# A change to a kernel

A Trainium2 kernel in raw Bass. Each change is traced through the code before it is run; then its result is given, and at the end why.

## The inputs

From the reference program:

~~~python
kernel_name = 'mk_sandwich_d1_jaxref_r8_4e9f6f'
~~~

The reference program's inputs, by name, type and shape:

~~~text
L0_attn_x: float32 [8, 256, 256]
L0_attn_w_down_q: float32 [192, 256]
L0_attn_b_down_q: float32 [192]
L0_attn_w_up_q: float32 [256, 192]
L0_attn_b_up_q: float32 [256]
L0_attn_w_down_kv: float32 [64, 256]
L0_attn_b_down_kv: float32 [64]
L0_attn_w_up_k: float32 [256, 64]
L0_attn_b_up_k: float32 [256]
L0_attn_w_up_v: float32 [256, 64]
L0_attn_b_up_v: float32 [256]
L0_attn_wq_r: float32 [256, 192]
L0_attn_bq_r: float32 [256]
L0_attn_wk_r: float32 [256, 64]
L0_attn_bk_r: float32 [256]
L0_attn_wo: float32 [256, 256]
L0_attn_bo: float32 [256]
L0_ffn_router_w: float32 [8, 256]
L0_ffn_gate_up_proj: float32 [8, 256, 1024]
L0_ffn_down_proj: float32 [8, 512, 256]
L0_ffn_shared_gate_w: float32 [256, 512]
L0_ffn_shared_up_w: float32 [256, 512]
L0_ffn_shared_down_w: float32 [512, 256]
~~~

## The kernel

This version passes the check below. Parts that the changes do not touch are left out, as marked.

~~~python
from contextlib import ExitStack
import numpy as np
import concourse.bass as bass
from concourse import mybir
F32 = mybir.dt.float32
BF16 = mybir.dt.bfloat16
I32 = mybir.dt.int32
ALU = mybir.AluOpType
ACT = mybir.ActivationFunctionType
AX = mybir.AxisListType
ds = bass.ds
P = 128
B, S, D = 8, 256, 256
NH, HD = 16, 16
DQ, DKV = 192, 64
E, I = 8, 512
NT = B * S // P
TB = S // P
KT = D // P
NR = NT + E - 1
HALF = NT // 2
EPS = 1e-5
SCALE = 1.0 / float(np.sqrt(HD))
NPART = 3
K_SLOTS = (0, 0, 0, 1, 1, 2)
Q_SLOTS = (0, 1, 2, 0, 1, 0)
NSLOT = len(K_SLOTS)
ROWS = NSLOT * HD
MROWS = ROWS + NPART
HT = P // HD
WLEN = KT * 2 * I + (I // P) * D
C_ID, C_TRI, C_COS, C_SIN = 0, 128, 256, 512
C_DESC, C_TILE, C_LE, C_NUM = 768, 776, 792, 856
C_END = C_NUM + NR
def head_minor(a):
    return np.moveaxis(a.reshape(*a.shape[:-1], -1, HT, HD), -1, -2).reshape(a.shape)
# ... lines 37 to 53 left out
    t[:, C_NUM:C_NUM + NR] = np.arange(NR)
    return t
def program(nc, x, const, w_down, w_q, w_kv, w_out, w_router, bias_col, bias_v, bias_o,
            gate_up, down, sh_gate, sh_up, sh_down, out):
    x_tok = nc.dram_tensor("x_tok", [NT * P, D], F32, kind="Internal").ap()
    x_exp = nc.dram_tensor("x_exp", [NR * P, D], F32, kind="Internal").ap()
    y_tok = nc.dram_tensor("y_tok", [NT * P, D], F32, kind="Internal").ap()
    y_exp = nc.dram_tensor("y_exp", [NR * P, D], F32, kind="Internal").ap()
    with ExitStack() as ctx:
        def sb(name, shape, dt=F32):
            return ctx.enter_context(nc.sbuf_tensor(name, shape, dt))
        def sem(name):
            return ctx.enter_context(nc.semaphore(name))
        wall = sb("wall", [P, E + 1, WLEN])
        x_sb = sb("x_sb", [P, NT, D])
# ... lines 69 to 104 left out
        stats = {n: sb(f"stats_{n}", [P, TB, 6]) for n in ("in", "at", "ff")}
        mv = {n: sb(f"mv_{n}", [P, TB, 2]) for n in ("in", "at", "ff")}
        mv2 = sb("mv2", [P, NT, 2])
        var = {n: sb(f"var_{n}", [P, TB]) for n in ("in", "at", "ff")}
# ... lines 109 to 127 left out
        pos_i = sb("pos_i", [P, NT], I32)
        pos_cur = sb("pos_cur", [P, 2], I32)
        ffn = stacks[:, :, :, :, :].rearrange("p a b h c -> p (a b h c)").bitcast(F32)
        xl = ffn[:, 0:512].rearrange("p (n c) -> p n c", n=2)
        xT = ffn[:, 512:768]
        sg = ffn[:, 1024:1536]
        hid = ffn[:, 1536:2048]
        hT = ffn[:, 2048:2560]
        ys = ffn[:, 2560:3072].rearrange("p (n c) -> p n c", n=2)
        routed = ffn[:, 3072:3584].rearrange("p (n c) -> p n c", n=2)
        shared = ffn[:, 3584:4096].rearrange("p (n c) -> p n c", n=2)
        z_sb = ffn[:, 4096:4608].rearrange("p (n c) -> p n c", n=2)
        mv_f = ffn[:, 4608:4612].rearrange("p (n c) -> p n c", n=2)
        rstd_f = ffn[:, 4612:4614]
        xr = pv[:, :].rearrange("p (n c) -> p n c", n=NT)
        bank = [ctx.enter_context(nc.psum_tensor(f"bank{i}", [P, 512], F32)) for i in range(8)]
        st_bank, sm_bank, av_bank, w0, w1, w2 = bank[0:2], bank[2:4], bank[4], bank[5], bank[6], bank[7]
        def two(t):
            return t[:, :].rearrange("p (a c) -> p a c", a=2)
        names = """passed x0_in x_in attn_w const_in
            xn_ready xnT_ps xnT_sb ct_ps ct_sb k0_ps q0_ps kr_sb qr_sb k_swap q_swap k_mul q_mul k_rot
            q_rot k0_done q0_done qk1_ps qk1_sb v_ps v_ready kh qh k_res q_res km qm kl ql stacked
            sm_ps sm_max m_parts mT_ps mT_sb m_rows0 m_rows1 st_ready exp_done av_done o_copied
            avT_ps rec_ready a_ready aT_ps aT_sb wo_ps y_ready yn_ready x1_ready mv2_kept xn2_ready xn2_out
            xn2T_ps xn2T_sb rt_ps logits_sb setup_pool setup_dve bias_sum id_ready
            in_stats in_aggr in_var in_rstd at_stats at_aggr at_var at_rstd
            ff_stats ff_aggr ff_var ff_rstd out_stats out_aggr out_var out_rstd
            w_in w67_in zeroed
            rt rt_exp oh_ready rank_ps pos_ready xr_ready scattered0
            xl_in0 xl_in1 xT_ps xT_sb g_ps u_ps sg_sb h_sb hT_ps hT_sb y_ps ys_sb y_out0 y_out1
            idx_ready gathered0 gathered1 sh_in0 sh_in1 z_ready zn_ready fin_ready out_done0 out_done1""".split()
        sm = {n: sem(n) for n in names}
        def counted(value):
            return not isinstance(value, int) or value > 0
        block = ctx.enter_context(nc.Block())
        STEPS = {h: [] for h in range(NH)}
        for h, step in ((0, "A_xnT"), (1, "m1_here"), (1, "A_ct"), (2, "A_k0"), (3, "A_q0"), (4, "A_qk1"), (5, "A_v"),
# ... lines 165 to 167 left out
        SM_AT = {9: (0, 2), 10: (2, 4), 11: (4, 6), 12: (6, 8), 13: (8, 11), 14: (11, 14), 15: (14, 16)}
        def run_slot(b, par, head, steps, first=False, last=False):
            for h in range(NH):
# ... lines 171 to 181 left out
                if h in SM_AT and not last:
                    for u in range(*SM_AT[h]):
                        steps["SM"](b + 1, 1 - par, u)
        def run_attention(eng, head, steps, tail):
            for step in ("A_xnT", "A_ct", "A_k0", "A_q0", "A_qk1", "A_v"):
                steps[step](0, 0)
# ... lines 188 to 198 left out
            tail()
        def nothing(*_):
            return None
        ALL = ("A_xnT", "A_ct", "A_k0", "A_q0", "A_qk1", "A_v", "D_avT0", "D_avT1", "D_aT", "D_wo",
               "D_xn2T", "D_router", "m", "SM")
        LAST = NT + NR - 1
        R0, B0 = HALF, HALF + NR
        def rows_of(tensors, seq, kind):
            n = {"A": seq, "R": seq - R0, "B": seq + HALF - B0}[kind]
            return tensors[kind == "R"][ds(P * n, P), :]
        def run_ffn(eng, front, body, final=nothing):
            front(0, 0, 0, "A")
            for c in range(2):
                body(c, 0, c, "A", "A")
            with eng.Fori(1, (HALF - 2) // 2) as i:
                for c in range(2):
                    body(2 * i + c, i, c, "A", "A")
            for s in (HALF - 2, HALF - 1):
                body(s, s // 2, s % 2, "A", "A" if s < HALF - 1 else "R")
            with eng.Fori(0, (NR - 1) // 2) as i:
                for c in range(2):
                    body(2 * i + R0 + c, i + R0 // 2, c, "R", "R")
            body(B0 - 1, (B0 - 1) // 2, (B0 - 1) % 2, "R", "B")
            for c in range(2):
                body(B0 + c, (B0 + c) // 2, (B0 + c) % 2, "B", "B")
                final(c, 0, c)
            with eng.Fori(1, (HALF - 2) // 2) as i:
                for c in range(2):
                    body(2 * i + B0 + c, i + (B0 + c) // 2, (B0 + c) % 2, "B", "B")
                    final(2 * i + c, i, c)
            body(LAST - 1, (LAST - 1) // 2, (LAST - 1) % 2, "B", "B")
            final(HALF - 2, (HALF - 2) // 2, 0)
            body(LAST, LAST // 2, LAST % 2, "B", None)
            final(HALF - 1, (HALF - 1) // 2, 1)
            with eng.Fori(0, (NT - HALF) // 2) as i:
                for c in range(2):
                    final(2 * i + HALF + c, i + HALF // 2, c)
        @block.sync
        def _(sp):
            x_t = x.rearrange("(n p) d -> p n d", p=P)
            sp.dma_start(x_sb[:, 0:TB, :], x_t[:, 0:TB, :]).then_inc(sm["x0_in"], 16)
            sp.dma_start(cst[:, :], const).then_inc(sm["const_in"], 16)
            loads = ((wd_sb[:, :, :], w_down.rearrange("(k p) n -> p k n", p=P)),
# ... lines 242 to 249 left out
            for dst, src in loads:
                sp.dma_start(dst, src).then_inc(sm["attn_w"], 16)
            sp.dma_start(x_sb[:, TB:NT, :], x_t[:, TB:NT, :]).then_inc(sm["x_in"], 16)
            def stack(b, par):
                if counted(NH * (b - 1)):
                    sp.wait_ge(sm["st_ready"], NH * (b - 1))
                    sp.sem_inc(sm["passed"], 1)
# ... lines 257 to 268 left out
            def m_rows(b, par, half):
                sp.wait_ge(sm["mT_sb"], 2 * b + half + 1)
                sp.dma_start(stacks[ROWS:MROWS, par, 0, 8 * half:8 * half + 8, :],
                             mT[:, :]).then_inc(sm[f"m_rows{half}"], 16)
            def xn2_store(b, par):
                sp.wait_ge(sm["xn2_ready"], TB * (b + 1))
                sp.dma_start(x_tok[ds(S * b, S), :].rearrange("(t p) d -> p t d", p=P),
                             xn2[:, :, :]).then_inc(sm["xn2_out"], 16)
            def weights(e, sig="w_in"):
                one = wall[:, ds(e, 1), :].rearrange("p e w -> p (e w)")
                sp.dma_start(one[:, 0:KT * 2 * I].rearrange("p (k f) -> p k f", k=KT),
                             gate_up[ds(D * e, D), :].rearrange("(k p) f -> p k f", p=P)
                             ).then_inc(sm[sig], 16)
                sp.dma_start(one[:, KT * 2 * I:WLEN].rearrange("p (k n) -> p k n", n=D),
                             down[ds(I * e, I), :].rearrange("(k p) n -> p k n", p=P)
                             ).then_inc(sm[sig], 16)
            def head(b, par, h, first):
                if h == NH - 1 and first:
                    sp.wait_ge(sm["setup_pool"], 1)
                    sp.dma_start(x_exp.rearrange("(n p) d -> p n d", p=P),
                                 zero[:, :].unsqueeze(1).to_broadcast([P, NR, D])).then_inc(sm["zeroed"], 16)
                if h == NH - 2:
                    if isinstance(b, int) and b == B - 1:
# ... lines 292 to 304 left out
            def tail():
                xn2_store(B - 1, 1)
                sp.wait_ge(sm["rt_ps"], B)
                sp.wait_ge(sm["xn2_out"], 16 * B)
                for e in (E - 2, E - 1):
                    weights(e, "w67_in")
            run_attention(sp, head, steps, tail)
            sp.wait_ge(sm["xn2_out"], 16 * B)
            def load(seq, n, p, kind):
                if counted(seq - 1):
                    sp.wait_ge(sm["xT_ps"], seq - 1)
                if kind == "R" and isinstance(seq, int) and seq == R0:
                    sp.wait_ge(sm["scattered0"], 16 * NT)
                sp.dma_start(xl[:, p, :], rows_of((x_tok, x_exp), seq, kind)).then_inc(sm[f"xl_in{p}"], 16)
            def body(seq, n, p, kind, then):
                if then:
                    load(seq + 1, n + p, 1 - p, then)
            def final(j, n, p):
                if counted(j - 1):
                    sp.wait_ge(sm["z_ready"], j - 1)
                sp.dma_start(shared[:, p, :], y_tok[ds(P * j, P), :]).then_inc(sm[f"sh_in{p}"], 16)
                sp.wait_ge(sm["fin_ready"], j + 1)
                sp.dma_start(out[ds(P * j, P), :], z_sb[:, p, :]).then_inc(sm[f"out_done{p}"], 16)
            def final_gated(j, n, p):
                if isinstance(j, int) and j == HALF - 1:
                    final(j, n, p)
                    if counted(16 * ((LAST + 2) // 2)):
                        sp.wait_ge(sm["y_out0"], 16 * ((LAST + 2) // 2))
                    sp.wait_ge(sm["y_out1"], 16 * ((LAST + 1) // 2))
                else:
                    final(j, n, p)
            run_ffn(sp, load, body, final_gated)
            sp.wait_ge(sm["out_done0"], 16 * NT // 2)
            sp.wait_ge(sm["out_done1"], 16 * NT // 2)
        @block.gpsimd
        def _(pool):
            pool.memset(zero[:, :], 0.0).then_inc(sm["setup_pool"], 1)
            pool.memset(neg_half[:, :], -0.5).then_inc(sm["setup_pool"], 1)
            pool.wait_ge(sm["setup_pool"], 2)
            def power(name, count, out_ap, in_ap, n):
                if counted(count):
                    pool.wait_ge(sm[f"{name}_var"], count)
                pool.tensor_tensor(out_ap, in_ap, neg_half[:, 0:1].to_broadcast([P, n]), ALU.pow
                                   ).then_inc(sm[f"{name}_rstd"], 1)
            def rotate(k, b):
                pool.wait_ge(sm[f"{k}_swap"], b + 1)
                pool.tensor_tensor(yr[k][:, :], yr[k][:, :], cst[:, C_COS:C_COS + S],
                                   ALU.mult).then_inc(sm[f"{k}_mul"], 1)
                pool.tensor_tensor(swp[k][:, :], swp[k][:, :], cst[:, C_SIN:C_SIN + S],
                                   ALU.mult).then_inc(sm[f"{k}_mul"], 1)
                pool.wait_ge(sm[f"{k}_mul"], 2 * b + 2)
                pool.tensor_tensor(yr[k][:, :], yr[k][:, :], swp[k][:, :], ALU.add
                                   ).then_inc(sm[f"{k}_rot"], 1)
            def split(k, b):
                pool.wait_ge(sm[f"{k}h"], b + 1)
                pool.tensor_tensor(full[k], full[k], parts[k][:, 0, :, :], ALU.subtract
                                   ).then_inc(sm[f"{k}_res"], 1)
                pool.wait_ge(sm[f"{k}m"], b + 1)
                pool.tensor_tensor(parts[k][:, 2, :, :], full[k], parts[k][:, 1, :, :], ALU.subtract
                                   ).then_inc(sm[f"{k}l"], 1)
# ... lines 365 to 368 left out
            def splits(b, par):
                split("k", b)
                split("q", b)
            steps["A_v"] = splits
            def d_wo(b, par):
                power("at", b + 1, rstd["at"][:, :], var["at"][:, :], TB)
                pool.wait_ge(sm["yn_ready"], TB * (b + 1))
                tile = x_sb[:, ds(TB * b, TB), :]
                pool.tensor_tensor(tile, tile, y_sb[:, :, :], ALU.add).then_inc(sm["x1_ready"], 1)
            steps["D_wo"] = d_wo
            steps["D_xn2T"] = lambda b, par: power("ff", b + 1, rstd2[:, ds(TB * b, TB)], var["ff"][:, :], TB)
            def tail():
                d_wo(B - 1, 1)
                steps["D_xn2T"](B - 1, 1)
            run_attention(pool, nothing, steps, tail)
            pool.wait_ge(sm["pos_ready"], 1)
            pool.wait_ge(sm["zeroed"], 16)
            for j in range(NT):
                pool.wait_ge(sm["xr_ready"], j + 1)
                pool.indirect_dma_start(
                    out=x_exp, out_offset=bass.IndirectOffsetOnAxis(ap=pos_i[:, j:j + 1], axis=0),
                    in_=xr[:, j, :], in_offset=None).then_inc(sm["scattered0"], 16)
            def final(j, n, p):
                if not (isinstance(n, int) and n == 0):
                    if counted(16 * n):
                        pool.wait_ge(sm[f"gathered{p}"], 16 * n)
                pool.tensor_copy(pos_cur[:, p:p + 1], pos_i[:, ds(j, 1)]).then_inc(sm["idx_ready"], 1)
                pool.wait_ge(sm["idx_ready"], j + 1)
                pool.sem_inc(sm["passed"], 1)
                if counted(j - 1):
                    pool.wait_ge(sm["z_ready"], j - 1)
                    pool.sem_inc(sm["passed"], 1)
                pool.indirect_dma_start(
                    out=routed[:, p, :], out_offset=None, in_=y_exp,
                    in_offset=bass.IndirectOffsetOnAxis(ap=pos_cur[:, p:p + 1], axis=0)).then_inc(sm[f"gathered{p}"], 16)
                pool.wait_ge(sm[f"gathered{p}"], 16 * (n + 1))
                pool.wait_ge(sm[f"sh_in{p}"], 16 * (n + 1))
                if counted(16 * n):
                    pool.wait_ge(sm[f"out_done{p}"], 16 * n)
                pool.tensor_tensor(z_sb[:, p, :], routed[:, p, :], shared[:, p, :], ALU.add
                                   ).then_inc(sm["z_ready"], 1)
                power("out", j + 1, rstd_f[:, p:p + 1], var["in"][:, p:p + 1], 1)
                pool.wait_ge(sm["zn_ready"], j + 1)
                pool.tensor_tensor(z_sb[:, p, :], z_sb[:, p, :],
                                   x_sb[:, ds(j, 1), :].rearrange("p a c -> p (a c)"), ALU.add
                                   ).then_inc(sm["fin_ready"], 1)
            pool.wait_ge(sm["y_out0"], 16 * ((B0 + 1) // 2))
            pool.wait_ge(sm["y_out1"], 16 * (B0 // 2))
            for c in range(2):
                final(c, 0, c)
            with pool.Fori(1, NT // 2) as i:
                for c in range(2):
                    final(2 * i + c, i, c)
        @block.scalar
        def _(act):
            def xnT_copy(b, par):
                act.wait_ge(sm["xnT_ps"], b + 1)
                act.activation(xnT, two(w0), ACT.Copy).then_inc(sm["xnT_sb"], 1)
            def ct_copy(b, par):
                if isinstance(b, int) and b == 0:
                    act.wait_ge(sm["bias_sum"], 1)
                act.wait_ge(sm["ct_ps"], b + 1)
                if counted(b):
                    act.wait_ge(sm["v_ps"], b)
                for m in range(2):
                    act.activation(ctT[:, m, :], two(w1)[:, m, :], ACT.Identity, bias=bcol[:, m:m + 1]
                                   ).then_inc(sm["ct_sb"], 1)
            def rope_copy(k, bank_, col):
                def f(b, par):
                    act.wait_ge(sm[f"{k}0_ps"], b + 1)
                    if counted(b):
                        act.wait_ge(sm[f"{k}0_done"], b)
                    act.activation(yr[k][:, :], two(bank_)[:, 1, :], ACT.Identity,
                                   bias=bcol[:, col:col + 1]).then_inc(sm[f"{k}r_sb"], 1)
                return f
            def qk1_copy(b, par):
                act.wait_ge(sm["qk1_ps"], b + 1)
                if counted(b):
                    act.wait_ge(sm["kl"], b)
                if counted(b):
                    act.wait_ge(sm["ql"], b)
                act.activation(kf[:, 1, :], two(w0)[:, 1, :], ACT.Identity, bias=bcol[:, 7:8]
                               ).then_inc(sm["qk1_sb"], 1)
                act.activation(qf[:, 1, :], two(w0)[:, 0, :], ACT.Identity, bias=bcol[:, 3:4]
                               ).then_inc(sm["qk1_sb"], 1)
            def high_mid(b, par):
                act.wait_ge(sm["qk1_sb"], 2 * b + 2)
                if counted(16 * 4 * NSLOT * b):
                    act.wait_ge(sm["stacked"], 16 * 4 * NSLOT * b)
                for k in ("k", "q"):
                    act.wait_ge(sm[f"{k}0_done"], b + 1)
                    act.activation(parts[k][:, 0, :, :], full[k], ACT.Copy).then_inc(sm[f"{k}h"], 1)
                for k in ("k", "q"):
                    act.wait_ge(sm[f"{k}_res"], b + 1)
                    act.activation(parts[k][:, 1, :, :], full[k], ACT.Copy).then_inc(sm[f"{k}m"], 1)
            def mT_copy(b, par, half):
                act.wait_ge(sm["mT_ps"], 2 * b + half + 1)
                if half:
                    act.wait_ge(sm["m_rows0"], 16 * (b + 1))
                else:
                    if counted(16 * b):
                        act.wait_ge(sm["m_rows1"], 16 * b)
                act.activation(mT[:, :], w2[:, 0:P].bitcast(BF16)[0:NPART * NH // 2, :], ACT.Copy
                               ).then_inc(sm["mT_sb"], 1)
            def o_copy(b, half):
                act.wait_ge(sm["av_done"], NH * b + 8 * half + 8)
                if counted(2 * b):
                    act.wait_ge(sm["avT_ps"], 2 * b)
                act.activation(o_sb[:, 2 * half:2 * half + 2, :], two(av_bank), ACT.Copy
                               ).then_inc(sm["o_copied"], 1)
            def head(b, par, h, first):
                act.wait_ge(sm["st_ready"], NH * b + h + 1)
                if counted(NH * b + h - 3):
                    act.wait_ge(sm["av_done"], NH * b + h - 3)
                act.activation(probs[:, h % 4, :], st_bank[h % 2][:, :], ACT.Exp, scale=SCALE
                               ).then_inc(sm["exp_done"], 1)
                if h == 0 and not first:
                    o_copy(b - 1, 1)
                if h == 8:
                    o_copy(b, 0)
# ... lines 489 to 496 left out
            def aT_copy(b, par):
                act.wait_ge(sm["aT_ps"], b + 1)
                if counted(b):
                    act.wait_ge(sm["wo_ps"], b)
                act.activation(aT[:, :, :], two(w2), ACT.Copy).then_inc(sm["aT_sb"], 1)
            def xn2T_copy(b, par):
                act.wait_ge(sm["xn2T_ps"], b + 1)
                if counted(b):
                    act.wait_ge(sm["rt_ps"], b)
                act.activation(xn2T[:, :, :], two(w2), ACT.Copy).then_inc(sm["xn2T_sb"], 1)
            steps["D_aT"] = aT_copy
            steps["D_xn2T"] = xn2T_copy
            def tail():
                o_copy(B - 1, 1)
                aT_copy(B - 1, 1)
                xn2T_copy(B - 1, 1)
            run_attention(act, head, steps, tail)
            act.wait_ge(sm["rt"], 1)
            act.activation(score[:, :], lmax[:, :], ACT.Exp, scale=-1.0).then_inc(sm["rt_exp"], 1)
            def front(seq, n, p, kind):
                act.wait_ge(sm["xT_ps"], seq + 1)
                act.activation(xT, bank[0][:, 0:KT * P], ACT.Copy).then_inc(sm["xT_sb"], 1)
                act.wait_ge(sm["g_ps"], seq + 1)
                act.activation(sg, bank[1][:, :], ACT.Silu).then_inc(sm["sg_sb"], 1)
            def body(seq, n, p, kind, then):
                if then:
                    front(seq + 1, n + p, 1 - p, then)
                act.wait_ge(sm["y_ps"], seq + 1)
                if counted(16 * n):
                    act.wait_ge(sm[f"y_out{p}"], 16 * n)
                act.activation(ys[:, p, :], bank[4][:, 0:D], ACT.Copy).then_inc(sm["ys_sb"], 1)
                act.wait_ge(sm["ys_sb"], seq + 1)
                act.dma_start(rows_of((y_tok, y_exp), seq, kind), ys[:, p, :]).then_inc(sm[f"y_out{p}"], 16)
            run_ffn(act, front, body)
        @block.vector
        def _(dve):
            dve.memset(ones_bf[:, :], 1.0).then_inc(sm["setup_dve"], 1)
            for par in range(2):
                dve.memset(v_aug[:, par, :, :, HD:2 * HD], 1.0).then_inc(sm["setup_dve"], 1)
# ... lines 536 to 539 left out
            def ln_head(name, b, tiles, stat, mean_var, var_ap, n):
                for t in range(n):
                    dve.bn_stats(stat[:, t, :], tiles(t)).then_inc(sm[f"{name}_stats"], 1)
                dve.wait_ge(sm[f"{name}_stats"], n * (b + 1))
                dve.sem_inc(sm["passed"], 1)
                for t in range(n):
                    dve.bn_aggr(mean_var(t), stat[:, t, :]).then_inc(sm[f"{name}_aggr"], 1)
                dve.wait_ge(sm[f"{name}_aggr"], n * (b + 1))
            def a_norm(b, par):
                if isinstance(b, int) and b <= 1:
                    dve.wait_ge(sm["x0_in" if b == 0 else "x_in"], 16)
                tiles = lambda t: x_sb[:, ds(TB * b + t, 1), :].rearrange("p a c -> p (a c)")
                ln_head("in", b, tiles, stats["in"], lambda t: mv["in"][:, t, :], var["in"], TB)
# ... lines 553 to 557 left out
                for t in range(TB):
                    dve.tensor_scalar(xn[:, t, :], tiles(t), mv["in"][:, t, 0:1], rstd["in"][:, t:t + 1],
                                      ALU.subtract, ALU.mult).then_inc(sm["xn_ready"], 1)
            SWAP = [i ^ HT for i in range(32)]
            def swap(k, col, bank_):
                def f(b, par):
                    dve.wait_ge(sm[f"{k}r_sb"], b + 1)
                    dve.sem_inc(sm["passed"], 1)
                    dve.stream_shuffle(swp[k][:, :], yr[k][:, :], SWAP).then_inc(sm[f"{k}_swap"], 1)
                return f
            def add0(k, col, bank_):
                def f(b, par):
                    dve.wait_ge(sm[f"{k}_rot"], b + 1)
                    if counted(b):
                        dve.wait_ge(sm[f"{k}l"], b)
                    dve.scalar_tensor_tensor(full[k][:, 0, :], two(bank_)[:, 0, :], bcol[:, col:col + 1],
                                             yr[k][:, :], ALU.add, ALU.add).then_inc(sm[f"{k}0_done"], 1)
                return f
            k_swap, q_swap = swap("k", 5, w0), swap("q", 2, w1)
            k_add, q_add = add0("k", 5, w0), add0("q", 2, w1)
            def v_add(b, par):
                dve.wait_ge(sm["v_ps"], b + 1)
                if counted(NH * (b - 1)):
                    dve.wait_ge(sm["av_done"], NH * (b - 1))
                dve.tensor_tensor(v_aug[:, par, :, :, 0:HD],
                                  two(w1).rearrange("p t (h d) -> p t h d", d=HD),
                                  bv_sb[:, :].rearrange("p (h d) -> p h d", d=HD).unsqueeze(1)
                                  .to_broadcast([P, TB, NH, HD]), ALU.add).then_inc(sm["v_ready"], 1)
            def sm_max(b, par, u):
                half, qt, pair = u // 8, (u // 4) % 2, u % 4
                dve.wait_ge(sm["sm_ps"], NH * b + u + 1)
                dve.tensor_reduce(nmax[:, half, qt, 2 * pair:2 * pair + 2], two(sm_bank[u % 2]), AX.X,
                                  ALU.max, negate=True).then_inc(sm["sm_max"], 1)
# ... lines 591 to 647 left out
            def d_router(b, par):
                dve.wait_ge(sm["rt_ps"], b + 1)
                dve.tensor_copy(logits[:, ds(TB * b, TB), :],
                                w2[:, 0:TB * E].rearrange("p (t e) -> p t e", e=E)).then_inc(sm["logits_sb"], 1)
# ... lines 652 to 654 left out
            def q0_step(b, par):
                k_add(b, par)
                q_swap(b, par)
# ... lines 658 to 667 left out
            def bias_sums():
                if counted(16 * 8):
                    dve.wait_ge(sm["attn_w"], 16 * 8)
                dve.tensor_tensor(bcol[:, 3:4], bcol[:, 8:9], bcol[:, 9:10], ALU.add)
                dve.tensor_tensor(bcol[:, 7:8], bcol[:, 10:11], bcol[:, 11:12], ALU.add
                                  ).then_inc(sm["bias_sum"], 1)
            bias_sums()
            def tail():
                b = B - 1
                divide(0)(b, 1)
                divide(1)(b, 1)
                d_wo(b, 1)
                d_xn2(b, 1)
                d_router(b, 1)
            run_attention(dve, nothing, steps, tail)
            done = [0]
            def chain(ins):
                done[0] += 1
                ins.then_inc(sm["rt"], 1)
                if counted(done[0]):
                    dve.wait_ge(sm["rt"], done[0])
            def spread(ap, n):
                return ap.unsqueeze(2).to_broadcast([P, NT, n])
# ... lines 691 to 716 left out
            chain(dve.tensor_reduce(pos[:, :], work_r[:, :, :], AX.X, ALU.add))
            dve.tensor_copy(pos_i[:, :], pos[:, :]).then_inc(sm["pos_ready"], 1)
            dve.wait_ge(sm["mv2_kept"], B)
            for j in range(NT):
                dve.tensor_scalar(xr[:, j, :], x_sb[:, j, :], mv2[:, j, 0:1], gain[:, j:j + 1],
                                  ALU.subtract, ALU.mult).then_inc(sm["xr_ready"], 1)
            chain(dve.tensor_tensor(cmp_e[:, :, :], cnt[:, 2, :].unsqueeze(1).to_broadcast([P, NR, E]),
                                    cst[:, C_NUM:C_NUM + NR].unsqueeze(2).to_broadcast([P, NR, E]), ALU.is_le))
            chain(dve.tensor_reduce(eid[:, :], cmp_e[:, :, :], AX.X, ALU.add))
            chain(dve.tensor_scalar(eid[:, :], eid[:, :], float(E - 1), None, ALU.min))
            dve.tensor_copy(eid_i[:, :], eid[:, :]).then_inc(sm["pos_ready"], 1)
            def front(seq, n, p, kind):
                dve.wait_ge(sm["sg_sb"], seq + 1)
                dve.wait_ge(sm["u_ps"], seq + 1)
                dve.tensor_tensor(hid, sg, bank[2][:, :], ALU.mult).then_inc(sm["h_sb"], 1)
            def body(seq, n, p, kind, then):
                dve.wait_ge(sm["hT_ps"], seq + 1)
                dve.tensor_copy(hT, bank[3][:, :]).then_inc(sm["hT_sb"], 1)
                if then:
                    front(seq + 1, n + p, 1 - p, then)
            def final(j, n, p):
                dve.wait_ge(sm["z_ready"], j + 1)
                dve.bn_stats(stats["in"][:, p, :], z_sb[:, p, :]).then_inc(sm["out_stats"], 1)
                dve.wait_ge(sm["out_stats"], j + 1)
                dve.sem_inc(sm["passed"], 1)
                dve.bn_aggr(mv_f[:, p, :], stats["in"][:, p, :]).then_inc(sm["out_aggr"], 1)
                dve.wait_ge(sm["out_aggr"], j + 1)
                dve.tensor_scalar(var["in"][:, p:p + 1], mv_f[:, p, 1:2], EPS, None, ALU.add
                                  ).then_inc(sm["out_var"], 1)
                dve.wait_ge(sm["out_rstd"], j + 1)
                dve.tensor_scalar(z_sb[:, p, :], z_sb[:, p, :], mv_f[:, p, 0:1], rstd_f[:, p:p + 1],
                                  ALU.subtract, ALU.mult).then_inc(sm["zn_ready"], 1)
            run_ffn(dve, front, body, final)
        @block.tensor
        def _(pe):
            ident = cst[:, C_ID:C_ID + P]
            def products(out_ap, pairs):
                for n, (lhsT, rhs) in enumerate(pairs):
                    last = pe.matmul(out_ap, lhsT, rhs, start=(n == 0), stop=(n == len(pairs) - 1))
                return last
            def turn(out_ap, in_ap):
                return pe.transpose(out_ap, in_ap, ident)
            def a_xnT(b, par):
                if isinstance(b, int) and b == 0:
                    pe.wait_ge(sm["const_in"], 16)
                pe.wait_ge(sm["xn_ready"], TB * (b + 1))
                if counted(2 * b):
                    pe.wait_ge(sm["qk1_sb"], 2 * b)
                for k in range(KT):
                    for t in range(TB):
                        last = turn(two(w0)[:, k, P * t:P * t + P], xn[:, t, P * k:P * k + P])
                last.then_inc(sm["xnT_ps"], 1)
# ... lines 769 to 779 left out
            def a_k0(b, par):
                pe.wait_ge(sm["ct_sb"], 2 * b + 2)
                for r in range(2):
                    last = products(two(w0)[:, r, :], [(wkv_sb[:, D * r:D * r + P], ctT[:, 1, :])])
                last.then_inc(sm["k0_ps"], 1)
            def a_q0(b, par):
                for r in range(2):
                    last = products(two(w1)[:, r, :], [(wq_sb[:, k, D * r:D * r + P], ctT[:, k, :])
                                                       for k in range(KT)])
                last.then_inc(sm["q0_ps"], 1)
            def a_qk1(b, par):
                pe.wait_ge(sm["kr_sb"], b + 1)
                pe.wait_ge(sm["k0_done"], b + 1)
                products(two(w0)[:, 0, :], [(wq_sb[:, k, D * r + P:D * r + 2 * P], ctT[:, k, :])
                                            for k in range(KT) for r in range(2)])
                products(two(w0)[:, 1, :], [(wkv_sb[:, D * r + P:D * r + 2 * P], ctT[:, 1, :])
                                            for r in range(2)]).then_inc(sm["qk1_ps"], 1)
            def a_v(b, par):
                pe.wait_ge(sm["qr_sb"], b + 1)
                pe.wait_ge(sm["q0_done"], b + 1)
                for t in range(TB):
                    last = products(two(w1)[:, t, :], [(ctT[:, 1, P * t:P * t + P], wkv_sb[:, 2 * D:3 * D])])
                last.then_inc(sm["v_ps"], 1)
# ... lines 803 to 871 left out
            def a_turn(b, par):
                pe.wait_ge(sm["a_ready"], 2 * b + 2)
                for k in range(KT):
                    for t in range(TB):
                        last = turn(two(w2)[:, k, P * t:P * t + P], a_sb[:, t, P * k:P * k + P])
                last.then_inc(sm["aT_ps"], 1)
            def d_wo(b, par):
                pe.wait_ge(sm["aT_sb"], b + 1)
                for t in range(TB):
                    last = products(two(w2)[:, t, :], [(aT[:, k, P * t:P * t + P], wo_sb[:, k, :])
                                                       for k in range(KT)])
                last.then_inc(sm["wo_ps"], 1)
            def d_xn2T(b, par):
                pe.wait_ge(sm["xn2_ready"], TB * (b + 1))
                for k in range(KT):
                    for t in range(TB):
                        last = turn(two(w2)[:, k, P * t:P * t + P], xn2[:, t, P * k:P * k + P])
                last.then_inc(sm["xn2T_ps"], 1)
            def d_router(b, par):
                pe.wait_ge(sm["xn2T_sb"], b + 1)
                for t in range(TB):
                    last = products(w2[:, E * t:E * t + E], [(xn2T[:, k, P * t:P * t + P], wr_sb[:, k, :])
                                                             for k in range(KT)])
                last.then_inc(sm["rt_ps"], 1)
# ... lines 896 to 898 left out
            def tail():
                b = B - 1
                probs_v(b, 1, NH - 1)
                for step in ("D_avT0", "D_avT1", "D_aT", "D_wo", "D_xn2T", "D_router"):
                    steps[step](b, 1)
# ... lines 904 to 917 left out
            pe.wait_ge(sm["w_in"], 16 * (2 * (E - 2) + 3))
            def gate_up_of(kind, seq):
                if kind != "R":
                    return lambda k, r: wall[:, E, 2 * I * k + I * r:2 * I * k + I * r + I], \
                           lambda k: wall[:, E, KT * 2 * I + D * k:KT * 2 * I + D * k + D]
                e = pe.value_load(eid_i[0:1, ds(seq - R0, 1)], min_val=0, max_val=E - 1)
                flat_w = wall[:, :, :].rearrange("p e w -> p (e w)")
                return lambda k, r: flat_w[:, ds(e * WLEN + 2 * I * k + I * r, I)], \
                       lambda k: flat_w[:, ds(e * WLEN + KT * 2 * I + D * k, D)]
            def x_turn(seq, n, p, kind):
                pe.wait_ge(sm[f"xl_in{p}"], 16 * (n + 1))
                for k in range(KT):
                    last = turn(bank[0][:, P * k:P * k + P], xl[:, p, P * k:P * k + P])
                last.then_inc(sm["xT_ps"], 1)
            def gate_and_up(seq, n, p, kind):
                w, _ = gate_up_of(kind, seq)
                pe.wait_ge(sm["xT_sb"], seq + 1)
                for r, sig in ((0, "g_ps"), (1, "u_ps")):
                    products(bank[1 + r][:, :], [(xT[:, P * k:P * k + P], w(k, r)) for k in range(KT)]
                             ).then_inc(sm[sig], 1)
            def front(seq, n, p, kind):
                x_turn(seq, n, p, kind)
                gate_and_up(seq, n, p, kind)
            def body(seq, n, p, kind, then):
                if then:
                    x_turn(seq + 1, n + p, 1 - p, then)
                pe.wait_ge(sm["h_sb"], seq + 1)
                for k in range(I // P):
                    last = turn(bank[3][:, P * k:P * k + P], hid[:, P * k:P * k + P])
                last.then_inc(sm["hT_ps"], 1)
                if then == "R" and kind == "A":
                    pe.wait_ge(sm["pos_ready"], 2)
                    pe.wait_ge(sm["w67_in"], 64)
                if then:
                    gate_and_up(seq + 1, n + p, 1 - p, then)
                _, w = gate_up_of(kind, seq)
                pe.wait_ge(sm["hT_sb"], seq + 1)
                if counted(seq):
                    pe.wait_ge(sm["ys_sb"], seq)
                products(bank[4][:, 0:D], [(hT[:, P * k:P * k + P], w(k)) for k in range(I // P)]
                         ).then_inc(sm["y_ps"], 1)
            run_ffn(pe, front, body)
def kernel(**inputs):
    import concourse.bacc as bacc
    from concourse.bass_utils import run_bass_kernel_spmd
    g = {k: np.asarray(v) for k, v in inputs.items()}
    f = np.float32
    def padded(a, rows):
        return np.concatenate([np.zeros((rows, a.shape[1]), f), a], 0)
    wq = np.zeros((D, 2 * D), f)
    wq[0:DQ, 0:D] = head_minor(g["L0_attn_w_up_q"].T)
    wq[0:DQ, D:2 * D] = head_minor(g["L0_attn_wq_r"].T)
    wkv = np.concatenate([padded(head_minor(g["L0_attn_w_up_k"].T), P - DKV),
                          padded(head_minor(g["L0_attn_wk_r"].T), P - DKV),
                          padded(g["L0_attn_w_up_v"].T, P - DKV)], 1)
    col = np.zeros((P, 12), f)
    bd = np.concatenate([g["L0_attn_b_down_q"], g["L0_attn_b_down_kv"]]).reshape(2, P)
    bq, bqr, bk, bkr = (head_minor(g[f"L0_attn_{n}"]).reshape(2, P) for n in ("b_up_q", "bq_r", "b_up_k", "bk_r"))
    for c, v in ((0, bd[0]), (1, bd[1]), (2, bq[0]), (4, bqr[0]), (5, bk[0]), (6, bkr[0]),
                 (8, bq[1]), (9, bqr[1]), (10, bk[1]), (11, bkr[1])):
        col[:, c] = v
    arrays = {
        "x": g["L0_attn_x"].reshape(B * S, D),
        "const": constants(),
        "w_down": np.concatenate([g["L0_attn_w_down_q"].T, g["L0_attn_w_down_kv"].T], 1),
        "w_q": wq, "w_kv": wkv,
        "w_out": g["L0_attn_wo"].T, "w_router": g["L0_ffn_router_w"].T,
        "bias_col": col,
        "bias_v": np.zeros(0), "bias_o": np.zeros(0),
        "gate_up": g["L0_ffn_gate_up_proj"].reshape(E * D, 2 * I),
        "down": g["L0_ffn_down_proj"].reshape(E * I, D),
        "sh_gate": g["L0_ffn_shared_gate_w"], "sh_up": g["L0_ffn_shared_up_w"],
        "sh_down": g["L0_ffn_shared_down_w"],
    }
    arrays["bias_v"] = g["L0_attn_b_up_v"].reshape(1, D)
    arrays["bias_o"] = g["L0_attn_bo"].reshape(1, D)
    nc = bacc.Bacc("TRN2", target_bir_lowering=False, num_devices=1)
    aps = []
    for n in list(arrays):
        arrays[n] = np.ascontiguousarray(arrays[n])
        aps.append(nc.dram_tensor(n, list(arrays[n].shape), F32, kind="ExternalInput").ap())
    out = nc.dram_tensor("out", [B * S, D], F32, kind="ExternalOutput").ap()
    program(nc, *aps, out)
    r = run_bass_kernel_spmd(nc, [arrays], core_ids=[0])
    return r.results[0]["out"].reshape(B, S, D)
~~~

## The check

Each version is built for the chip and then run in the instruction-level simulator with its race detector on. The run must end, and the outputs must be finite and agree with the reference within bounds. A version can fail by a data race, a semaphore race, a deadlock, NaN or inf, wrong values, a read of memory that it has not written, or a refusal by the build. The simulator fills memory that was never written with NaN and refuses most reads of bytes that still belong to an earlier tile.

## Change 1, to the kernel above

~~~diff
--- before.py
+++ after.py
@@ -57,7 +57,6 @@
             gate_up, down, sh_gate, sh_up, sh_down, out):
     x_tok = nc.dram_tensor("x_tok", [NT * P, D], F32, kind="Internal").ap()
     x_exp = nc.dram_tensor("x_exp", [NR * P, D], F32, kind="Internal").ap()
-    y_tok = nc.dram_tensor("y_tok", [NT * P, D], F32, kind="Internal").ap()
     y_exp = nc.dram_tensor("y_exp", [NR * P, D], F32, kind="Internal").ap()
     with ExitStack() as ctx:
         def sb(name, shape, dt=F32):
@@ -134,14 +133,17 @@
         hid = ffn[:, 1536:2048]
         hT = ffn[:, 2048:2560]
         ys = ffn[:, 2560:3072].rearrange("p (n c) -> p n c", n=2)
-        routed = ffn[:, 3072:3584].rearrange("p (n c) -> p n c", n=2)
-        shared = ffn[:, 3584:4096].rearrange("p (n c) -> p n c", n=2)
-        z_sb = ffn[:, 4096:4608].rearrange("p (n c) -> p n c", n=2)
-        mv_f = ffn[:, 4608:4612].rearrange("p (n c) -> p n c", n=2)
-        rstd_f = ffn[:, 4612:4614]
+        z_sb = ffn[:, 3072:4096].rearrange("p (n g c) -> p n g c", n=2, g=2)
+        mv_f = ffn[:, 4096:4104].rearrange("p (n g c) -> p n g c", n=2, g=2)
+        rstd_f = ffn[:, 4104:4108].rearrange("p (n g) -> p n g", n=2)
+        var_f = ffn[:, 4108:4112].rearrange("p (n g) -> p n g", n=2)
+        stats_f = ffn[:, 4112:4136].rearrange("p (n g c) -> p n g c", n=2, g=2)
+        y_first = ffn[:, 4608:4608 + HALF * D].rearrange("p (n c) -> p n c", n=HALF)
         xr = pv[:, :].rearrange("p (n c) -> p n c", n=NT)
+        routed = xr
         bank = [ctx.enter_context(nc.psum_tensor(f"bank{i}", [P, 512], F32)) for i in range(8)]
         st_bank, sm_bank, av_bank, w0, w1, w2 = bank[0:2], bank[2:4], bank[4], bank[5], bank[6], bank[7]
+        y_bank = bank[4], bank[7]
         def two(t):
             return t[:, :].rearrange("p (a c) -> p a c", a=2)
         names = """passed x0_in x_in attn_w const_in
@@ -155,7 +157,7 @@
             w_in w67_in zeroed
             rt rt_exp oh_ready rank_ps pos_ready xr_ready scattered0
             xl_in0 xl_in1 xT_ps xT_sb g_ps u_ps sg_sb h_sb hT_ps hT_sb y_ps ys_sb y_out0 y_out1
-            idx_ready gathered0 gathered1 sh_in0 sh_in1 z_ready zn_ready fin_ready out_done0 out_done1""".split()
+            gathered0 gathered1 gathered2 z_ready zn_ready fin_ready out_done0 out_done1""".split()
         sm = {n: sem(n) for n in names}
         def counted(value):
             return not isinstance(value, int) or value > 0
@@ -203,10 +205,10 @@
                "D_xn2T", "D_router", "m", "SM")
         LAST = NT + NR - 1
         R0, B0 = HALF, HALF + NR
-        def rows_of(tensors, seq, kind):
+        def rows_of(seq, kind):
             n = {"A": seq, "R": seq - R0, "B": seq + HALF - B0}[kind]
-            return tensors[kind == "R"][ds(P * n, P), :]
-        def run_ffn(eng, front, body, final=nothing):
+            return (x_exp if kind == "R" else x_tok)[ds(P * n, P), :]
+        def run_ffn(eng, front, body, final=nothing, before_finals=nothing):
             front(0, 0, 0, "A")
             for c in range(2):
                 body(c, 0, c, "A", "A")
@@ -215,10 +217,13 @@
                     body(2 * i + c, i, c, "A", "A")
             for s in (HALF - 2, HALF - 1):
                 body(s, s // 2, s % 2, "A", "A" if s < HALF - 1 else "R")
-            with eng.Fori(0, (NR - 1) // 2) as i:
+            for s in (R0, R0 + 1):
+                body(s, s // 2, s % 2, "R", "R")
+            with eng.Fori(1, (NR - 1) // 2) as i:
                 for c in range(2):
                     body(2 * i + R0 + c, i + R0 // 2, c, "R", "R")
             body(B0 - 1, (B0 - 1) // 2, (B0 - 1) % 2, "R", "B")
+            before_finals()
             for c in range(2):
                 body(B0 + c, (B0 + c) // 2, (B0 + c) % 2, "B", "B")
                 final(c, 0, c)
@@ -230,9 +235,6 @@
             final(HALF - 2, (HALF - 2) // 2, 0)
             body(LAST, LAST // 2, LAST % 2, "B", None)
             final(HALF - 1, (HALF - 1) // 2, 1)
-            with eng.Fori(0, (NT - HALF) // 2) as i:
-                for c in range(2):
-                    final(2 * i + HALF + c, i + HALF // 2, c)
         @block.sync
         def _(sp):
             x_t = x.rearrange("(n p) d -> p n d", p=P)
@@ -315,27 +317,22 @@
                     sp.wait_ge(sm["xT_ps"], seq - 1)
                 if kind == "R" and isinstance(seq, int) and seq == R0:
                     sp.wait_ge(sm["scattered0"], 16 * NT)
-                sp.dma_start(xl[:, p, :], rows_of((x_tok, x_exp), seq, kind)).then_inc(sm[f"xl_in{p}"], 16)
+                sp.dma_start(xl[:, p, :], rows_of(seq, kind)).then_inc(sm[f"xl_in{p}"], 16)
             def body(seq, n, p, kind, then):
                 if then:
                     load(seq + 1, n + p, 1 - p, then)
-            def final(j, n, p):
-                if counted(j - 1):
-                    sp.wait_ge(sm["z_ready"], j - 1)
-                sp.dma_start(shared[:, p, :], y_tok[ds(P * j, P), :]).then_inc(sm[f"sh_in{p}"], 16)
-                sp.wait_ge(sm["fin_ready"], j + 1)
-                sp.dma_start(out[ds(P * j, P), :], z_sb[:, p, :]).then_inc(sm[f"out_done{p}"], 16)
-            def final_gated(j, n, p):
-                if isinstance(j, int) and j == HALF - 1:
-                    final(j, n, p)
-                    if counted(16 * ((LAST + 2) // 2)):
-                        sp.wait_ge(sm["y_out0"], 16 * ((LAST + 2) // 2))
-                    sp.wait_ge(sm["y_out1"], 16 * ((LAST + 1) // 2))
-                else:
-                    final(j, n, p)
-            run_ffn(sp, load, body, final_gated)
-            sp.wait_ge(sm["out_done0"], 16 * NT // 2)
-            sp.wait_ge(sm["out_done1"], 16 * NT // 2)
+            def store(c, p):
+                sp.wait_ge(sm["fin_ready"], c + 1)
+                sp.dma_start(out.rearrange("(g r) d -> r g d", g=2)[ds(P * c, P), :, :], z_sb[:, p, :, :]
+                             ).then_inc(sm[f"out_done{p}"], 16)
+            def final(c, n, p):
+                if not (isinstance(c, int) and c < 2):
+                    store(c - 2, p)
+            run_ffn(sp, load, body, final)
+            store(HALF - 2, 0)
+            store(HALF - 1, 1)
+            sp.wait_ge(sm["out_done0"], 16 * HALF // 2)
+            sp.wait_ge(sm["out_done1"], 16 * HALF // 2)
         @block.gpsimd
         def _(pool):
             pool.memset(zero[:, :], 0.0).then_inc(sm["setup_pool"], 1)
@@ -388,37 +385,28 @@
                 pool.indirect_dma_start(
                     out=x_exp, out_offset=bass.IndirectOffsetOnAxis(ap=pos_i[:, j:j + 1], axis=0),
                     in_=xr[:, j, :], in_offset=None).then_inc(sm["scattered0"], 16)
-            def final(j, n, p):
-                if not (isinstance(n, int) and n == 0):
-                    if counted(16 * n):
-                        pool.wait_ge(sm[f"gathered{p}"], 16 * n)
-                pool.tensor_copy(pos_cur[:, p:p + 1], pos_i[:, ds(j, 1)]).then_inc(sm["idx_ready"], 1)
-                pool.wait_ge(sm["idx_ready"], j + 1)
-                pool.sem_inc(sm["passed"], 1)
-                if counted(j - 1):
-                    pool.wait_ge(sm["z_ready"], j - 1)
-                    pool.sem_inc(sm["passed"], 1)
-                pool.indirect_dma_start(
-                    out=routed[:, p, :], out_offset=None, in_=y_exp,
-                    in_offset=bass.IndirectOffsetOnAxis(ap=pos_cur[:, p:p + 1], axis=0)).then_inc(sm[f"gathered{p}"], 16)
-                pool.wait_ge(sm[f"gathered{p}"], 16 * (n + 1))
-                pool.wait_ge(sm[f"sh_in{p}"], 16 * (n + 1))
-                if counted(16 * n):
-                    pool.wait_ge(sm[f"out_done{p}"], 16 * n)
-                pool.tensor_tensor(z_sb[:, p, :], routed[:, p, :], shared[:, p, :], ALU.add
-                                   ).then_inc(sm["z_ready"], 1)
-                power("out", j + 1, rstd_f[:, p:p + 1], var["in"][:, p:p + 1], 1)
-                pool.wait_ge(sm["zn_ready"], j + 1)
-                pool.tensor_tensor(z_sb[:, p, :], z_sb[:, p, :],
-                                   x_sb[:, ds(j, 1), :].rearrange("p a c -> p (a c)"), ALU.add
+            def gather(c, name):
+                for j in (HALF + c, c):
+                    pool.indirect_dma_start(
+                        out=routed[:, j, :], out_offset=None, in_=y_exp,
+                        in_offset=bass.IndirectOffsetOnAxis(ap=pos_i[:, j:j + 1], axis=0)).then_inc(sm[name], 16)
+            def before_finals():
+                pool.wait_ge(sm["scattered0"], 16 * NT)
+                pool.wait_ge(sm["y_out0"], 16 * ((NR + 1) // 2))
+                pool.wait_ge(sm["y_out1"], 16 * (NR // 2))
+                for c, name in ((0, "gathered0"), (1, "gathered1"), (2, "gathered2"), (3, "gathered2")):
+                    gather(c, name)
+            x_two = x_sb[:, :, :].rearrange("p (g n) d -> p n g d", g=2)
+            def final(c, n, p):
+                power("out", c + 1, rstd_f[:, p, :], var_f[:, p, :], 2)
+                pool.wait_ge(sm["zn_ready"], 2 * c + 2)
+                pool.tensor_tensor(z_sb[:, p, :, :], z_sb[:, p, :, :],
+                                   x_two[:, ds(c, 1), :, :].rearrange("p a g d -> p (a g) d"), ALU.add
                                    ).then_inc(sm["fin_ready"], 1)
-            pool.wait_ge(sm["y_out0"], 16 * ((B0 + 1) // 2))
-            pool.wait_ge(sm["y_out1"], 16 * (B0 // 2))
-            for c in range(2):
-                final(c, 0, c)
-            with pool.Fori(1, NT // 2) as i:
-                for c in range(2):
-                    final(2 * i + c, i, c)
+                if isinstance(c, int) and c == 0:
+                    for rest in range(4, HALF):
+                        gather(rest, "gathered2")
+            run_ffn(pool, nothing, nothing, final, before_finals)
         @block.scalar
         def _(act):
             def xnT_copy(b, par):
@@ -521,12 +509,19 @@
             def body(seq, n, p, kind, then):
                 if then:
                     front(seq + 1, n + p, 1 - p, then)
+                if kind == "B":
+                    return
                 act.wait_ge(sm["y_ps"], seq + 1)
-                if counted(16 * n):
-                    act.wait_ge(sm[f"y_out{p}"], 16 * n)
-                act.activation(ys[:, p, :], bank[4][:, 0:D], ACT.Copy).then_inc(sm["ys_sb"], 1)
+                if kind == "A":
+                    act.activation(y_first[:, ds(seq, 1), :].rearrange("p a c -> p (a c)"), y_bank[p][:, 0:D],
+                                   ACT.Copy).then_inc(sm["ys_sb"], 1)
+                    return
+                if not (isinstance(seq, int) and seq < R0 + 2):
+                    if counted(16 * (n - R0 // 2)):
+                        act.wait_ge(sm[f"y_out{p}"], 16 * (n - R0 // 2))
+                act.activation(ys[:, p, :], y_bank[p][:, 0:D], ACT.Copy).then_inc(sm["ys_sb"], 1)
                 act.wait_ge(sm["ys_sb"], seq + 1)
-                act.dma_start(rows_of((y_tok, y_exp), seq, kind), ys[:, p, :]).then_inc(sm[f"y_out{p}"], 16)
+                act.dma_start(y_exp[ds(P * (seq - R0), P), :], ys[:, p, :]).then_inc(sm[f"y_out{p}"], 16)
             run_ffn(act, front, body)
         @block.vector
         def _(dve):
@@ -734,19 +729,39 @@
                 dve.tensor_copy(hT, bank[3][:, :]).then_inc(sm["hT_sb"], 1)
                 if then:
                     front(seq + 1, n + p, 1 - p, then)
-            def final(j, n, p):
-                dve.wait_ge(sm["z_ready"], j + 1)
-                dve.bn_stats(stats["in"][:, p, :], z_sb[:, p, :]).then_inc(sm["out_stats"], 1)
-                dve.wait_ge(sm["out_stats"], j + 1)
+            def normalise(c, p):
+                dve.wait_ge(sm["out_rstd"], c + 1)
+                for g in range(2):
+                    dve.tensor_scalar(z_sb[:, p, g, :], z_sb[:, p, g, :], mv_f[:, p, g, 0:1],
+                                      rstd_f[:, p, g:g + 1], ALU.subtract, ALU.mult
+                                      ).then_inc(sm["zn_ready"], 1)
+            def final(c, n, p):
+                if not (isinstance(c, int) and c == 0):
+                    normalise(c - 1, 1 - p)
+                dve.wait_ge(sm["y_ps"], c + B0 + 1)
+                if isinstance(c, int) and c < 2:
+                    dve.wait_ge(sm[f"gathered{c}"], 32)
+                else:
+                    dve.wait_ge(sm["gathered2"], 32 * (HALF - 2))
+                    dve.wait_ge(sm[f"out_done{p}"], 16 * n)
+                for g, y in ((1, y_bank[(B0 + p) % 2][:, 0:D]),
+                             (0, y_first[:, ds(c, 1), :].rearrange("p a d -> p (a d)"))):
+                    dve.tensor_tensor(z_sb[:, p, g, :], y,
+                                      routed[:, ds(c + HALF * g, 1), :].rearrange("p a d -> p (a d)"), ALU.add
+                                      ).then_inc(sm["z_ready"], 1)
+                dve.wait_ge(sm["z_ready"], 2 * c + 2)
                 dve.sem_inc(sm["passed"], 1)
-                dve.bn_aggr(mv_f[:, p, :], stats["in"][:, p, :]).then_inc(sm["out_aggr"], 1)
-                dve.wait_ge(sm["out_aggr"], j + 1)
-                dve.tensor_scalar(var["in"][:, p:p + 1], mv_f[:, p, 1:2], EPS, None, ALU.add
+                for g in range(2):
+                    dve.bn_stats(stats_f[:, p, g, :], z_sb[:, p, g, :]).then_inc(sm["out_stats"], 1)
+                dve.wait_ge(sm["out_stats"], 2 * c + 2)
+                dve.sem_inc(sm["passed"], 1)
+                for g in range(2):
+                    dve.bn_aggr(mv_f[:, p, g, :], stats_f[:, p, g, :]).then_inc(sm["out_aggr"], 1)
+                dve.wait_ge(sm["out_aggr"], 2 * c + 2)
+                dve.tensor_scalar(var_f[:, p, :], mv_f[:, p, :, 1], EPS, None, ALU.add
                                   ).then_inc(sm["out_var"], 1)
-                dve.wait_ge(sm["out_rstd"], j + 1)
-                dve.tensor_scalar(z_sb[:, p, :], z_sb[:, p, :], mv_f[:, p, 0:1], rstd_f[:, p:p + 1],
-                                  ALU.subtract, ALU.mult).then_inc(sm["zn_ready"], 1)
             run_ffn(dve, front, body, final)
+            normalise(HALF - 1, 1)
         @block.tensor
         def _(pe):
             ident = cst[:, C_ID:C_ID + P]
@@ -952,9 +967,12 @@
                     gate_and_up(seq + 1, n + p, 1 - p, then)
                 _, w = gate_up_of(kind, seq)
                 pe.wait_ge(sm["hT_sb"], seq + 1)
-                if counted(seq):
-                    pe.wait_ge(sm["ys_sb"], seq)
-                products(bank[4][:, 0:D], [(hT[:, P * k:P * k + P], w(k)) for k in range(I // P)]
+                if kind == "B" and not (isinstance(seq, int) and seq < B0 + 2):
+                    pe.wait_ge(sm["z_ready"], 2 * (seq - B0) - 3)
+                else:
+                    if counted(seq - 1):
+                        pe.wait_ge(sm["ys_sb"], seq - 1)
+                products(y_bank[p][:, 0:D], [(hT[:, P * k:P * k + P], w(k)) for k in range(I // P)]
                          ).then_inc(sm["y_ps"], 1)
             run_ffn(pe, front, body)
 def kernel(**inputs):
~~~

### Trace

1. Hunks in order.
- `y_tok` is removed.
- `ffn` views: `z_sb` 3072:4096 (n, g, 256), `mv_f` 4096:4104, `rstd_f` 4104:4108, `var_f` 4108:4112, `stats_f` 4112:4136, `y_first` 4608:6656; `routed = xr` (`pv`); `y_bank = bank[4], bank[7]`.
- Semaphores: `idx_ready`, `sh_in0/1` go; `gathered2` comes.
- `rows_of` loses its tensor argument; `run_ffn` peels R0 and R0+1, adds `before_finals`, drops the tail loop.
- SP: `store(c, p)` of two tiles, lagging by 2.
- Pool: gathers into `routed`, `before_finals`, a two-tile `final`.
- ACT: A goes to `y_first`, B returns, R stores to `y_exp`.
- DVE: `normalise`, new `final`.
- PE: output to `y_bank[p]`, new waits.

2. Constants. NT=16, NR=23, HALF=8, R0=8, B0=31, LAST=38. A is seq 0..7, R is 8..30, B is 31..38; p = seq % 2 everywhere. The R part is 8, 9, then i=1..10 gives 10..29, then 30. Final c follows body 31+c with its own p = c % 2 and n = c // 2. The `stacks` shape is left out; `stacks[ROWS:MROWS, par, 0, 8*half:8*half+8, :]` shows 2 parities and 16 heads, and `y_first` needs 6656 fp32 per partition. The extent cannot be confirmed from printed lines.

3. `y_out` counts. Even R seqs 8..30 are 12 stores, `y_out0` ends at 192 = 16·((23+1)//2). Odd seqs 9..29 are 11, 176 = 16·(23//2). ACT's reuse wait `16 * (n - R0 // 2)`: seq 10, n=5, 16 (store of 8); seq 11, n=5, 16 (store of 9); seq 30, n=15, 176, the eleven even stores 8..28. One store per semaphore is in flight, so each count names one DMA. The gathers read `y_exp` only after both full totals.

4. `routed` over `xr`. Can a gather overwrite bytes the scatter still reads? `pool.wait_ge(sm["scattered0"], 16 * NT)` = 256 is the full count, and each scatter followed `xr_ready`. Each gather writes its own j: c=0 gives 8, 0; c=1 gives 9, 1; `gathered2` collects c=2..7, 12 DMAs, 192 = `32 * (HALF - 2)`. `gathered0` and `gathered1` are waited at 32, their totals. `pos_i` is covered by the kept `pos_ready` ≥ 1 wait. The Trainium skill, "DMA: Bandwidth & Descriptors", warns that partial counts of shared semaphores say nothing; all three waits here are totals.

5. Deadlock through `gathered2`? Pool issues c=4..7 after its final(0), which needs `out_var` ≥ 1 and `zn_ready` ≥ 2. DVE final(0) raises `out_var`; `normalise(0, 0)` runs at the top of DVE final(1), after DVE body(32), which needs `hT_ps` ≥ 33 and front(33). PE body(32) needs PE body(31), whose matmul waits `ys_sb` ≥ 30. SP load(33) waits `xT_ps` ≥ 32 only, since final(0) and final(1) on SP are empty. The chain ends, and DVE final(2) gets its 192.

6. SP lag. SP order: body(33) loads 34, final(2) is store(0) waiting `fin_ready` ≥ 1, met by step 5. DVE final(2) waits `out_done0` ≥ 16 from that store. SP body(34) loads 35, store(1) waits `fin_ready` ≥ 2, needing `normalise(1)` at the top of DVE final(2), after DVE front(34), whose load is already issued. In general store(c−2) needs front(32+c), loaded just before it. Last: store(6, 0), store(7, 1); `normalise(HALF - 1, 1)` brings `zn_ready` to 16 = 2·7+2. Four stores per parity give 64 = `16 * HALF // 2`.

7. PE reuse of `y_bank`. For A and R, seq writes bank p after `ys_sb` ≥ seq−1, the copy of seq−2, same bank. `ys_sb` rises once per A and R body, total 31. Seq 31 waits 30 (copy of 29, bank 7); seq 32 waits 31 (copy of 30, bank 4). Seq 33 waits `z_ready` ≥ 2·2−3 = 1: the first add of final(0) is g=1, reading `y_bank[(31+0)%2]` = bank 7, where seq 31 wrote. Seq 34 waits 3, the g=1 add of final(1), bank 4. Seq 38 waits 11, the first add of final(5), which reads seq 36. The Trainium skill, "PSUM — Partial Sum Buffer", gives the VectorE queue as strict FIFO, so increment 2c+1 belongs to the PSUM reader. The reader itself waits `y_ps` ≥ c+32, raised by seq 31+c. In the loop, seq is symbolic and takes the `z_ready` branch, correct for 33..36. Each group starts with `start=(n == 0)`.

8. Bank 7 is `w2`; was attention's last reader done before seq 1 writes it? DVE `d_router` copies `w2` to `logits`, then come the `chain` steps with waits on later DVE instructions, then `h_sb` from DVE front, which PE waits for in body(1). Any routing use of `w2` lies in left-out lines before the same `h_sb`. ACT's `xn2T_copy` precedes `rt_ps` through `xn2T_sb`.

9. `y_first`. ACT writes slot seq; DVE reads slot c in final(c). The removed `sh_in` wait is replaced by no direct wait, so a chain is needed. PE at seq 9 waits `ys_sb` ≥ 8, the completion of all eight A copies; seq 31 waits 30 and then raises `y_ps` to 32, which DVE final(0) waits for. Overwrite of `stacks`: the copy follows `y_ps` from PE, after all attention matmuls in PE program order; stack DMAs completed before PE read them. All 8 slots are written before reading.

10. `z_sb` slot p. Write by final(c) after `out_done{p}` ≥ 16n: c=2, 16 (store 0); c=7, n=3, 48 (stores 1, 3, 5). Only one store per parity is in flight, since store(c) needs final(c). Stats wait `z_ready` ≥ 2c+2, aggregates `out_stats`, variance `out_aggr`. `normalise(c)` waits `out_rstd` ≥ c+1, which follows `out_var` and so the stats reads. Pool adds after `zn_ready` ≥ 2c+2; SP stores after `fin_ready`.

11. Small buffers. `var_f[p]` rewritten at c+2: Pool's power(c) finished, since `normalise(c)` waited on it earlier on DVE. `rstd_f[p]` rewritten by power(c+2) after Pool waited `zn_ready` ≥ 2c+2. `mv_f[p]` and `stats_f[p]` rewritten at c+2 after the `out_done` wait, which follows `fin_ready` c+1 and thus `normalise(c)`. The old `z_sb`, `routed` region 3072:4096 has no other FFN user.

12. Values and operands. g=0 is token tile c: `y_first[c]` + `routed[c]`; g=1 is tile 8+c: seq 31+c loads row tile seq+8−31 = 8+c, plus `routed[c+8]`. `x_two` "(g n)" gives tiles c and 8+c; `out` "(g r)" has r=1024, row 128c + 1024g. The DVE add has one PSUM input; Pool touches SBUF only. `mv_f[:, p, :, 1]` is [P, 2] like `var_f[:, p, :]`. `x_two[:, ds(c,1)]` merges a size-1 dim. `out_done` waits use 16·n with n ≥ 1.

13. Weighing. Every count matches and no cycle appears. The riskiest new accesses are PE's overwrite of bank 7 at seq 33, closed by `pe.wait_ge(sm["z_ready"], 2 * (seq - B0) - 3)`, and DVE's read of `y_first`, closed transitively by `ys_sb` then `y_ps`. Open: the size of `stacks` and register use in the new loops. The version is expected to pass.

Verdict before the run: it passes the check (chance of passing: 77 in 100).

### Result

The version passed the check.

## Why change 1 passed

A near version deadlocked:

~~~text
DeadlockException: Deadlock detected!
simulate(): machine quiescent with 37 timeline(s) still parked — deadlock:
  core 0 I-1765: parked on SemWait { wait: SyncWait { sync_type: semaphore, id: 194, ant_name: Some("xT_ps"), wait_mode: sem_ge_imm, wait_value: Some(34), wait_reg: None }, receive_overhead_ns: 8 }
  core 0 I-2915: parked on SemWait { wait: SyncWait { sync_type: semaphore, id: 200, ant_name: Some("hT_ps"), wait_mode: sem_ge_imm, wait_value: Some(33), wait_reg: None }, receive_overhead_ns: 7 }
[cut]
~~~

From that version to this one:

~~~diff
--- before.py
+++ after.py
@@ -322,9 +322,14 @@
                 if then:
                     load(seq + 1, n + p, 1 - p, then)
-            def final(c, n, p):
+            def store(c, p):
                 sp.wait_ge(sm["fin_ready"], c + 1)
                 sp.dma_start(out.rearrange("(g r) d -> r g d", g=2)[ds(P * c, P), :, :], z_sb[:, p, :, :]
                              ).then_inc(sm[f"out_done{p}"], 16)
+            def final(c, n, p):
+                if not (isinstance(c, int) and c < 2):
+                    store(c - 2, p)
             run_ffn(sp, load, body, final)
+            store(HALF - 2, 0)
+            store(HALF - 1, 1)
             sp.wait_ge(sm["out_done0"], 16 * HALF // 2)
             sp.wait_ge(sm["out_done1"], 16 * HALF // 2)
~~~

The weak place is the order on the SP queue, which carries both the `xl` loads and the `out` stores. The change delays `normalise(c - 1, 1 - p)` to the top of the next DVE `final`, so `fin_ready` reaches 1 only after DVE body(32) and front(33), and front(33) needs load 33. The line `store(c - 2, p)` keeps this right: every wait on `fin_ready` stands behind the loads it depends on, and `store(HALF - 2, 0)` and `store(HALF - 1, 1)` drain the rest. The rule comes from the code: a `wait_ge` blocks all that its queue issues later.

In the near version SP final(0) waits `fin_ready` ≥ 1 right after load 32, before load 33. PE body(32) starts with `x_turn` of seq 33 and never gets `xl_in1`, so `xT_ps` stays at 33 and `hT_ps` at 32. That matches the message: I-1765 waits `xT_ps` ≥ 34 (likely ACT front(33)), I-2915 waits `hT_ps` ≥ 33 (likely DVE body(32)). DVE then never reaches `normalise(0, 0)`, and the cycle closes. The kernel before the change waited `fin_ready` without lag safely, because DVE normalised tile j inside final(j). The cycle is in semaphore counts and would hang a chip too (not run).

The trace in hindsight. The forecast was right. Steps 5 and 6 decided it: SP final(0) and final(1) are empty, so load 33 is issued before any `fin_ready` wait, which is the line the near version lacks. Step 6 says front(32+c) is "loaded just before it"; the load just before store(c−2) is seq 32+c only because body(31+c) loads seq+1, and that holds, but store(c−2) needs `normalise(c−2)` in DVE final(c−1), after front(31+c): store(1) at c=3 needs front(34), as the same step states, not front(35). So "needs front(32+c)" is false; the right value is front(31+c). Step 11 misnames a region: 3072:4096 held the old `routed` and `shared`, while the old `z_sb` lay at 4096:4608; its conclusion that the range has no other FFN user holds. Steps 2 and 8 rested on left-out lines. The result settles the size of `stacks` and register use.

To carry over. When a consumer step is pushed one trip later, recount every wait on its semaphore that sits on a queue which also issues loads: each load the delayed step needs must be issued ahead of that wait.
